# Lengthening the gather pipeline by one step across ScalarE, TensorE and VectorE (stage lags, tile-register lookahead, accumulate lag equal to BPI)

A Trainium2 kernel in raw Bass, reviewed for correctness before it was run.

## The reference

~~~python
import numpy as np
import jax
import jax.numpy as jnp
def _softmax(x, axis=-1):
    return jax.nn.softmax(x, axis=axis)
def _gelu(x):
    return jax.nn.gelu(x, approximate=True)
def _silu(x):
    return jax.nn.silu(x)
def _sigmoid(x):
    return jax.nn.sigmoid(x)
def _layernorm(x, axis=-1, eps=1e-05):
    m = jnp.mean(x, axis=axis, keepdims=True)
    v = jnp.var(x, axis=axis, keepdims=True)
    return (x - m) / jnp.sqrt(v + eps)
def _scatter_add(tgt, idx, src, axis=0):
    return tgt.at[idx].add(src)
def _segment_sum(src, seg, n):
    return jax.ops.segment_sum(src, seg, n)
kernel_name = 'mk_gnn_resnorm_d1_gnn_r8_f53b0b'
def setup_inputs(seed: int=0):
    np.random.seed(seed)
    _w = jnp.asarray
    def _rec_inputs():
        import jax
        import jax.numpy as jnp
        _gk = jax.random.key(seed)
        x = -0.0001006 + 1 * jax.random.normal(jax.random.fold_in(_gk, 1), (6250, 96), jnp.float32)
        src = jax.random.randint(jax.random.fold_in(_gk, 2), (200000,), 0, 6250, jnp.int32)
        dst = jnp.minimum((6250 * jax.random.uniform(jax.random.fold_in(_gk, 3), (200000,)) ** 2.0).astype(jnp.int32), 49999)
        _o = jnp.argsort(dst, stable=True)
        src = src[_o]
        dst = dst[_o]
        return (x, src, dst)
    x, src, dst = _rec_inputs()
    def _L0_gnn_setup():
        import jax, jax.numpy as jnp
        import numpy as np
        N_NODES = 6250
        N_EDGES = 100000
        D_MODEL = 96
        HEADS = 4
        key = jax.random.key(seed)
        ks = jax.random.split(key, 6)
        scale = 1.0 / np.sqrt(D_MODEL)
        return {'embeds': jax.random.normal(ks[0], (N_NODES, D_MODEL), dtype=jnp.float32), 'qW': jax.random.normal(ks[1], (D_MODEL, D_MODEL), dtype=jnp.float32) * scale, 'kW': jax.random.normal(ks[2], (D_MODEL, D_MODEL), dtype=jnp.float32) * scale, 'vW': jax.random.normal(ks[3], (D_MODEL, D_MODEL), dtype=jnp.float32) * scale, 'rows': jax.random.randint(ks[4], (N_EDGES,), 0, N_NODES, dtype=jnp.int32), 'cols': jax.random.randint(ks[5], (N_EDGES,), 0, N_NODES, dtype=jnp.int32)}
    _L0_gnn_all = _L0_gnn_setup()
    _L0_gnn_in = {k: v for k, v in _L0_gnn_all.items() if k in ('qW', 'kW', 'vW')}
    del _L0_gnn_all
    return {'x': x, 'src': src, 'dst': dst, 'L0_gnn_qW': _L0_gnn_in['qW'], 'L0_gnn_kW': _L0_gnn_in['kW'], 'L0_gnn_vW': _L0_gnn_in['vW']}
def reference(x, src, dst, L0_gnn_qW, L0_gnn_kW, L0_gnn_vW):
    import jax
    import jax.numpy as jnp
    def _L0_gnn_ref(embeds, qW, kW, vW, rows, cols):
        import jax, jax.numpy as jnp
        import numpy as np
        N_NODES = 6250
        N_EDGES = 100000
        D_MODEL = 96
        HEADS = 4
        nvar, d = embeds.shape
        dh = d // HEADS
        e = rows.shape[0]
        q = (embeds[rows] @ qW).reshape(e, HEADS, dh)
        k = (embeds[cols] @ kW).reshape(e, HEADS, dh)
        v = (embeds[cols] @ vW).reshape(e, HEADS, dh)
        scores = jnp.clip(jnp.einsum('ehd,ehd->eh', q, k), -10.0, 10.0)
        exp_s = jnp.exp(scores)
        norms = jax.ops.segment_sum(exp_s, rows, num_segments=nvar)[rows]
        w = exp_s / (norms + 1e-08)
        res = jax.ops.segment_sum(w[:, :, None] * v, rows, num_segments=nvar).reshape(nvar, d)
        return embeds + res
    x = _layernorm(x + _L0_gnn_ref(x, L0_gnn_qW, L0_gnn_kW, L0_gnn_vW, src, dst), axis=-1)
    return x
_drawn_inputs = setup_inputs
def setup_inputs(seed=0):
    import zlib
    import numpy as np
    out = dict(_drawn_inputs(seed))
    spreads = {}
    factors = {}
    for name, (base, spread) in spreads.items():
        noise = np.random.default_rng([zlib.crc32(name.encode()), seed]).standard_normal(out[name].shape)
        drawn = base * np.exp(spread * noise) if base else spread * noise
        out[name] = jnp.asarray(drawn.astype(out[name].dtype))
    for name, factor in factors.items():
        out[name] = (out[name] * factor).astype(out[name].dtype)
    return out
~~~

## The kernel before

This version passed the check below.

Parts that the change does not touch are left out, as marked.

~~~python
from contextlib import ExitStack
import concourse.bass as bass
from concourse import mybir
ALU = mybir.AluOpType
ACT = mybir.ActivationFunctionType
AX = mybir.AxisListType
F32 = mybir.dt.float32
BF16 = mybir.dt.bfloat16
I32 = mybir.dt.int32
U32 = mybir.dt.uint32
P = 128
HEADS = 4
CLIP = 10.0
EPS_W = 1e-8
EPS_LN = 1e-5
ROWS_IT = 16
GROUP = 8
UNIT = 4
PARTS = (32, 34, 32)
BPI = 6
TURN = 7
TSLOT = 4
BLK = 4
WROW = 196
TAG = 192
def timetable(parts, gathers, tables):
# ... lines 27 to 29 left out
    early = max(parts[0] // 2, pairs - parts[0])
    before = [(None, None, i if i < early else None, i if i < tables else None)
              for i in range(max(early, tables))]
    rows, gather = [], 0
    for p, n in enumerate(parts):
        for i in range(n):
            this = gather if gather < gstart[p] else None
            rank = early + i if p == 0 and early + i < pairs else None
            rows.append((start[p] + i, this, rank, None))
            gather += this is not None
    rows += [(None, j, None, None) for j in range(gather, gstart[-1])]
    return before, rows
def segments(rows, alone, begins):
    runs = []
    for row in rows:
        last = runs[-1][-1] if runs else None
        if (last and not (alone(row) or alone(last) or begins(row))
                and all((a is None) == (b is None) and (a is None or b == a + 1) for a, b in zip(last, row))):
            runs[-1].append(row)
        else:
            runs.append([row])
    return [(r[0], len(r)) for r in runs]
def gnn_program(nc, x, src, dst, wq, wk, wv, out):
    N, D = x.shape
    E = src.shape[0]
    DH = D // HEADS
    NPART = len(PARTS)
    NT = -(-N // P)
    NB = NT + 1
    FULL_NT = N // P
    NREST = N - FULL_NT * P
    NTAB = (NT + 1) * P
    EIT = ROWS_IT * P
    ITERS = sum(PARTS)
    IT0 = [sum(PARTS[:p]) for p in range(NPART)]
    EFULL = E // EIT
    EREST = E - EFULL * EIT
    BROWS = BLK * P
    GITERS = [-(-(n * EIT // BROWS + NT) // BPI) for n in PARTS]
    J0 = [sum(GITERS[:p]) for p in range(NPART)]
    JS = sum(GITERS)
    NBLK = JS * BPI
    SORTED = NBLK * BROWS
    GROUPS = ROWS_IT // GROUP
    BATCHES = 2 * GROUPS
    UNITS = ROWS_IT // UNIT
    PAIRS = ROWS_IT // 2
    KVS = 3
    STEPS = max(BPI, UNITS + 2, BATCHES + 1)
    FAR = 1 << 20
    AW = D + HEADS
# ... lines 81 to 83 left out
    CHUNKS = [(NT * c // 4, NT * (c + 1) // 4) for c in range(4)]
    TI = FULL_NT // TSLOT
    before, rows = timetable(PARTS, GITERS, TI)
    kv3 = nc.dram_tensor("kv3_table", (NTAB, 3 * 2 * D), BF16).ap()
    rows_dram = nc.dram_tensor("sorted_rows", (SORTED, WROW), F32).ap()
    base_tmp = nc.dram_tensor("base_tmp", (ITERS, GROUPS), I32).ap()
    over_tmp = nc.dram_tensor("over_tmp", (ITERS, 1), F32).ap()
    with ExitStack() as ctx:
        def sb(name, shape, dt):
            return ctx.enter_context(nc.sbuf_tensor(name, shape, dt))
        def sem(name):
            return ctx.enter_context(nc.semaphore(name))
# ... lines 96 to 108 left out
        q3 = sb("q3", [P, NT + 1, 3, D], BF16)
        acc = sb("acc", [P, NT + 1, AW], F32)
        x_all = sb("x_all", [P, NT, D], F32)
        src_i = sb("src_i", [P, ITERS, ROWS_IT], I32)
# ... lines 113 to 146 left out
        WORK = 15800
        work = sb("work", [P, WORK], F32)
        def share(at, shape, dt):
            n = 1
            for d in shape:
                n *= d
            words = n // 2 if dt == BF16 else n
            assert at + words <= WORK
            v = work[:, at:at + words]
            v = v if dt == F32 else v.bitcast(dt)
            if len(shape) == 1:
                return v, at + words
# ... lines 159 to 179 left out
        score, at = share(at, [BPI, BLK * HEADS], F32)
        clipped, at = share(at, [BPI, BLK, HEADS], F32)
        msg, at = share(at, [BPI, BLK, AW], F32)
        sq_all, at = share(0, [NT, D], F32)
        inv, at = share(at, [NT, HEADS], F32)
        stat, at = share(at, [5, NT], F32)
        def ps(name, shape):
            return ctx.enter_context(nc.psum_tensor(name, shape, F32))
# ... lines 188 to 193 left out
        turned = turn_bank[:, 0:BLK * P // 2].bitcast(BF16).rearrange("p (b n) -> p b n", b=BLK)
        sums = sum_bank[:, 0:AW]
        picked_q = q_bank[:, 0:BLK * D].rearrange("p (b d) -> p b d", b=BLK)
        ranks = [b[:, 0:NB * GROUP] for b in (rank_bank, q_bank)]
# ... lines 198 to 256 left out
        qk_made = sems("qk_made", BPI)
        score_made = sem("score_made")
        clip_made = sems("clip_made", BPI)
        exp_made = sems("exp_made", BPI)
        msg_made = sems("msg_made", BPI)
        sum_made = sems("sum_made", BPI)
# ... lines 263 to 267 left out
        NCONST = 21
        def lagged(s, lag, j, j1, drain=False):
            if s >= lag:
                return None if drain or s - lag >= BPI else (s - lag, j1)
            return None if isinstance(j, int) and j == 0 else (s - lag + BPI, j)
        def one_free(eng, sem_list, k, j, j1):
            if k:
                eng.wait_ge(sem_list[k - 1], j1)
            elif not (isinstance(j, int) and j == 0):
                eng.wait_ge(sem_list[-1], j)
# ... lines 278 to 282 left out
        def plus(eng, v, by):
            return v + by if isinstance(v, int) else eng.snap(v + by)
        def times(eng, v, by, more=0):
            return v * by + more if isinstance(v, int) else eng.snap(v * by + more)
        def loop(eng, n, emit):
            emit(0)
            with eng.Fori(0, n - 1) as i:
                emit(eng.snap(i + 1))
        COUNTED = ITERS * GROUPS
# ... lines 292 to 295 left out
        def run(eng, rows, emit, enter=None, begins=begins):
            for first, n in segments(rows, alone, begins):
                if enter:
                    enter(*first)
                if n == 1:
                    emit(*first)
                else:
                    with eng.Fori(0, n) as i:
                        emit(*(None if v is None else eng.snap(i + v) for v in first))
        def words(eng, regs, table, at, top):
            eng.reg_load(regs, table[0:1, bass.ds(at, len(regs))])
            return [eng.snap(x, min_val=0, max_val=top) for x in regs]
        def first_tiles(eng, regs, lag):
            eng.reg_load(regs[lag:], tile_i[0:1, 0:BPI - lag])
        def next_tiles(eng, regs, j, lag):
            eng.reg_load(regs, tile_i[0:1, bass.ds(times(eng, j, BPI, BPI - lag), BPI)])
        block = ctx.enter_context(nc.Block())
        @block.gpsimd
        def _(pool):
# ... lines 315 to 364 left out
            COUNTS = 3
# ... lines 366 to 403 left out
        def _(sp):
# ... lines 405 to 421 left out
            def outs(j):
                for s in range(TSLOT):
                    sp.wait_ge(low_made, times(sp, j, TSLOT, s + 1))
                    table_rows(bass.ds(j * (TSLOT * P) + s * P, P), parts3[:, s], table_out)
            def features(j):
# ... lines 427 to 436 left out
            def features_and_tails(j):
                features(j)
                if isinstance(j, int):
                    sp.wait_ge(consts, NCONST)
                    sp.wait_ge(tables_made, 1)
                pad_tails(times(sp, j, TSLOT), tail_regs[0:TSLOT], 0)
            loop(sp, TI, features_and_tails)
            pad_tails(FULL_NT, tail_regs[0:1], 0)
# ... lines 445 to 454 left out
            def with_tails(row):
# ... lines 456 to 459 left out
                n = it - IT0[p]
                return it, j, (p + 1) * TURN + n if p + 1 < NPART and n < TURN else None
            sp.wait_ge(table_out, 16 * FULL_NT)
            sp.wait_ge(rest_out, 32)
# ... lines 464 to 472 left out
            def emit(it, j, n):
# ... lines 474 to 494 left out
                if n is not None:
                    pad_tails(times(sp, n, TURN), tail_regs, part[0])
            sp_rows = [with_tails(row) for row in rows]
            run(sp, sp_rows, emit, enter,
# ... lines 499 to 508 left out
        def _(act):
# ... lines 510 to 516 left out
            def high(s, j, n, parts):
                act.wait_ge(proj_made, times(act, j, TSLOT, s + 1))
                act.activation(parts[0:n, 0, :], proj_ps[s][0:n, :], ACT.Copy).then_inc(high_made, 1)
            def keep_q(s, j, n, parts, to):
                act.wait_ge(low_made, times(act, j, TSLOT, s + 1))
                act.activation(to, parts[0:n, :, 2 * D:3 * D], ACT.Copy).then_inc(q_kept, 1)
            def enter(it, j, r, t):
# ... lines 524 to 531 left out
            def emit(it, j, r, t, drain=False):
                if it is not None:
                    it1, it64 = plus(act, it, 1), times(act, it, 16 * UNIT)
                    here = bass.ds(it, 1)
                if j is not None:
                    j1, j16 = plus(act, j, 1), times(act, j, 16, 16)
                for s in range(STEPS):
                    if t is not None:
                        if s == 1:
                            act.wait_ge(xT_made, plus(act, t, 1))
                            act.activation(xT[0:D], xT_ps, ACT.Copy).then_inc(xT_kept, 1)
                        if s == 2:
                            if not isinstance(t, int):
                                act.wait_ge(table_out, times(act, t, 16 * TSLOT))
                            for q in range(TSLOT):
                                high(q, t, P, parts3[:, q])
                        if s == 4:
                            for q in range(TSLOT):
                                keep_q(q, t, P, parts3[:, q],
                                       q3[:, bass.ds(times(act, t, TSLOT, q), 1), :, :].rearrange("p o a d -> p (o a) d"))
                    if j is not None:
                        if at := lagged(s, 0, j, j1, drain):
                            k, n = at
                            act.wait_ge(blk_in[k], j16)
                            act.activation(tags[:, k, :].unsqueeze(2), blk[:, k, :, TAG:TAG + 1], ACT.Copy
                                           ).then_inc(tag_made[k], 1)
                    if it is not None and s in (1, 3):
                        g = s // 2
                        cols = slice(g * GROUP, (g + 1) * GROUP)
                        if not (isinstance(it, int) and it == 0):
                            act.wait_ge(scattered[2 * g], it64)
                            act.wait_ge(scattered[2 * g + 1], it64)
                        act.activation(place_now[:, cols], place[:, here, cols].rearrange("p a b -> p (a b)"),
                                       ACT.Copy).then_inc(tags_made[g], 1)
                        act.activation(payload[:, cols, TAG:TAG + 1].rearrange("p a b -> p (a b)"),
                                       src_node[:, here, cols].rearrange("p a b -> p (a b)"), ACT.Copy
                                       ).then_inc(tags_made[g], 1)
                    if j is not None:
                        if at := lagged(s, 1, j, j1, drain):
                            k, n = at
                            act.wait_ge(turned_made[k], n)
                            act.activation(hot_T[:, k], turned, ACT.Copy).then_inc(hotT_made[k], 1)
                        if at := lagged(s, 3, j, j1, drain):
                            k, n = at
                            act.wait_ge(clip_made[k], n)
                            act.activation(msg[:, k, :, D:AW], clipped[:, k], ACT.Exp).then_inc(exp_made[k], 1)
                        if at := lagged(s, 1, j, j1, drain):
                            k, n = at
                            act.wait_ge(hot_made[k], n)
                            act.activation(hot_f[:, k], hot[:, k].rearrange("p n b -> p b n"), ACT.Copy)
                    if it is not None and 2 <= s <= UNITS + 1:
                        for n in (2 * s - 4, 2 * s - 3):
                            act.wait_ge(kv_made[n], it1)
                            act.activation(payload[:, 2 * n:2 * n + 2, 0:2 * D],
                                           kv_bank[n % KVS][:, 0:4 * D].rearrange("p (b d) -> p b d", b=2),
                                           ACT.Copy).then_inc(payload_made[n], 1)
                    if it is not None and s < UNITS:
                        act.wait_ge(spread_rows[s], it1)
                        slot_free(act, pick_made, s, 2, it, it1)
                        act.activation(dst_rows[:, s % 2], rows_bank[:], ACT.Copy).then_inc(rows_kept[s], 1)
            run(act, before + rows, emit, enter)
            emit(None, JS, None, None, drain=True)
            for c, (lo, hi) in enumerate(CHUNKS):
                act.wait_ge(centered, c + 1)
                act.activation(sq_all[:, lo:hi, :], acc[:, lo:hi, 0:D], ACT.Square).then_inc(square_made, 1)
            act.wait_ge(centered, len(CHUNKS) + 1)
            act.activation(stat[:, 3, :], stat[:, 2, :], ACT.Sqrt).then_inc(square_made, 1)
        @block.tensor
        def _(pe):
            pe.wait_ge(consts, NCONST)
            pe.wait_ge(edges_f, 2)
            for n in range(2 * ROWS_IT):
# ... lines 604 to 614 left out
                with pe.Fori(0, PARTS[p] // 2) as i:
                    for q in range(4):
                        pe.wait_ge(hits_made, pe.snap(i * 4 + (4 * pairs[0] + q + 1)))
                        pe.matmul(hist, ones_b[:], hits[:, q].rearrange("p t c -> p (t c)"),
                                  start=False, stop=False).then_inc(count_used, 1)
                pairs[0] += PARTS[p] // 2
                pe.matmul(hist, ones_b[:], zeros_b[:, 0:NB * GROUP], start=False, stop=True
                          ).then_inc(hist_made, 1)
            pe.wait_ge(tiles_made, 1)
            for c in range(2 * NPART):
                mm = pe.matmul(tile_ps[c // 2][:, (c % 2) * P:(c % 2 + 1) * P], tile_of[:, c:c + 1], ident_f[:],
                               start=True, stop=True)
            mm.then_inc(tilerow_made, 1)
            pe.wait_ge(tables_made, 1)
            pe.wait_ge(loads, 48)
            def turn(s, n, last):
                mm = pe.transpose(xT_ps[:, s, 0:n], x_in[0:n, s, :], ident_f[0:n, 0:n])
                if last:
                    mm.then_inc(xT_made, 1)
            def project(s, j, n):
                if not (isinstance(j, int) and j == 0):
                    pe.wait_ge(split_step, times(pe, j, 2 * TSLOT, s + 1 - 2 * TSLOT))
                pe.matmul(proj_ps[s][0:n, :], xT[0:D, s, 0:n], weights[:], start=True, stop=True
                          ).then_inc(proj_made, 1)
            pe.wait_ge(local_made, GROUPS)
            LQ = 2
            tile_regs = [pe.alloc_register(f"tile{k}") for k in range(BPI)]
            part = [0]
            def enter(it, j, r, t):
                if r is not None and 2 * r in IT0:
                    part[0] = IT0.index(2 * r)
                if it == 0:
                    pe.wait_ge(xT_kept, TI)
                    pe.wait_ge(x_loaded, 16 * (FULL_NT + 1))
                    turn(0, NREST, True)
                    pe.wait_ge(xT_kept, TI + 1)
                    project(0, TI, NREST)
                    pe.wait_ge(split_step, 2 * FULL_NT + 2)
                    pe.wait_ge(q_kept, FULL_NT + 1)
                if j == 0:
                    pe.wait_ge(masked_made, ITERS * GROUPS)
                    pe.wait_ge(carry_made, ITERS * GROUPS + NPART)
                    first_tiles(pe, tile_regs, LQ)
            def emit(it, j, r, t, drain=False):
                if it is not None:
                    it1, it16 = plus(pe, it, 1), times(pe, it, 16, 16)
                    sel = ident_b[0:ITERS, bass.ds(it, 1)].to_broadcast([ITERS, P])
                if j is not None:
                    j1 = plus(pe, j, 1)
                def total(h):
                    pe.wait_ge(hits_made, times(pe, r, BATCHES, COUNTED + h + 1))
                    pe.wait_ge(carry_made, times(pe, r, BATCHES, h + part[0] + 1))
                    for c in range(GROUP):
                        mm = pe.matmul(totals, ones_b[:], hits[:, h, :, c:c + 1].rearrange("p t c -> p (t c)"),
                                       start=(c == 0), stop=(c == GROUP - 1))
                    mm.then_inc(totals_made, 1)
                def rank(h):
                    now = hits[:, h]
                    to = ranks[h % 2].rearrange("p (t c) -> p t c", c=GROUP)
                    if h >= 2 or not isinstance(r, int) or r:
                        pe.wait_ge(masked_made, times(pe, r, BATCHES, h - 1))
                    pe.matmul(to, below_b[:], now, start=True, stop=False)
                    for c in range(GROUP - 1):
                        pe.matmul(to[:, :, c + 1:], ones_b[:],
                                  now[:, :, c:c + 1].to_broadcast([P, NB, GROUP - 1 - c]),
                                  start=False, stop=False)
                    pe.matmul(to, ident_f[:], carry[:, h].unsqueeze(2).to_broadcast([P, NB, GROUP]),
                              start=False, stop=True).then_inc(ranks_made, 1)
                for s in range(STEPS):
                    if t is not None and s == 0:
                        if not isinstance(t, int):
                            pe.wait_ge(xT_kept, t)
                        pe.wait_ge(x_loaded, times(pe, t, 16 * TSLOT, 16 * TSLOT))
                        for q in range(TSLOT):
                            turn(q, P, q == TSLOT - 1)
                    if t is not None and s == 1:
                        pe.wait_ge(xT_kept, plus(pe, t, 1))
                        for q in range(TSLOT):
                            project(q, t, P)
                    if j is not None:
                        if at := lagged(s, 2, j, j1, drain):
                            k, n = at
                            pe.wait_ge(hotT_made[k], n)
                            one_free(pe, qk_made, k, j, n)
                            tile = pe.snap(tile_regs[s], min_val=0, max_val=NT)
                            for b in range(BLK):
                                for a in range(3):
                                    mm = pe.matmul(picked_q[:, b, :], hot_T[:, k, b, :],
                                                   q3[:, bass.ds(tile, 1), a, :].rearrange("p a d -> p (a d)"),
                                                   start=(a == 0), stop=(a == 2))
                            mm.then_inc(q_made[k], 1)
                        if s == BPI - 1 and not drain:
                            next_tiles(pe, tile_regs, j, LQ)
                        if at := lagged(s, 1, j, j1, drain):
                            k, n = at
                            pe.wait_ge(hot_made[k], n)
                            one_free(pe, hotT_made, k, j, n)
                            for b in range(BLK):
                                mm = pe.transpose(turned[:, b, :], hot[:, k, :, b], ident_b[:])
                            mm.then_inc(turned_made[k], 1)
                    if it is not None and s < UNITS:
                        u = s
                        slot_free(pe, rows_kept, u, 1, it, it1)
                        pe.matmul(rows_bank[:], sel,
                                  dst_local[0:ITERS, UNIT * u:UNIT * (u + 1), :].rearrange("p a b -> p (a b)"),
                                  start=True, stop=True).then_inc(spread_rows[u], 1)
                    if it is not None and 2 <= s <= UNITS + 1:
                        u = s - 2
                        pe.wait_ge(pick_made[u], it1)
                        if u % 2 == 0:
                            pe.wait_ge(window_in[u // 2], it16)
                        for n in (2 * u, 2 * u + 1):
                            slot_free(pe, payload_made, n, KVS, it, it1)
                            for k in range(2):
                                to = kv_bank[n % KVS][:, k * 2 * D:(k + 1) * 2 * D]
                                row = (n % 2) * 2 + k
                                for a in range(3):
                                    mm = pe.matmul(to, pick[:, u % 2, row * P:(row + 1) * P],
                                                   window[:, u // 2, a, :], start=(a == 0), stop=(a == 2))
                            mm.then_inc(kv_made[n], 1)
                    if r is not None and 1 <= s <= BATCHES:
                        total(s - 1)
                        rank(s - 1)
                    if j is not None:
                        if at := lagged(s, 4, j, j1, drain):
                            k, n = at
                            pe.wait_ge(msg_made[k], n)
                            one_free(pe, acc_made, k, j, n)
                            for b in range(BLK):
                                mm = pe.matmul(sums, hot_f[:, k, b, :], msg[:, k, b, :],
                                               start=(b == 0), stop=(b == BLK - 1))
                            mm.then_inc(sum_made[k], 1)
            run(pe, before + rows, emit, enter)
            emit(None, JS, None, None, drain=True)
        @block.vector
        def _(dve):
            step = [0]
            def link(ins):
                step[0] += 1
                ins.then_inc(dve_step, 1)
                dve.wait_ge(dve_step, step[0])
            dve.memset(edge_i, NT * P).then_inc(edge_pads, 1)
            dve.memset(dest_i, N - 1).then_inc(edge_pads, 1)
            dve.wait_ge(edges_in, 64)
            dve.tensor_copy(edge_f[0:ITERS], edge_i[0:ITERS]).then_inc(edges_f, 1)
            dve.tensor_copy(dest_f[0:ITERS], dest_i[0:ITERS]).then_inc(edges_f, 1)
            dve.wait_ge(edges_f, 2)
            grouped = dest_f[0:ITERS].rearrange("p (g e) -> p g e", g=GROUPS)
            link(dve.tensor_reduce(span[0:ITERS, 0, :], grouped, AX.X, ALU.min))
            link(dve.tensor_reduce(span[0:ITERS, 1, :], grouped, AX.X, ALU.max))
# ... lines 765 to 789 left out
            for p in range(NPART):
# ... lines 791 to 796 left out
                if p == 0:
                    pair(0, fresh=True)
                    with dve.Fori(1, PARTS[p] // 2) as i:
                        pair(i)
                else:
                    with dve.Fori(0, PARTS[p] // 2) as i:
                        pair(i)
# ... lines 804 to 824 left out
                link(ins)
                link(dve.tensor_scalar(tail_i[0:1, p * NT:(p + 1) * NT], block_end[0:1, p, :],
                                       float(J0[p] * BPI - 1), None, ALU.add))
            dve.wait_ge(tilerow_made, 1)
            for p in range(NPART):
                link(dve.tensor_copy(tile_f[0:1, J0[p] * BPI:(J0[p] + GITERS[p]) * BPI],
                                     tile_ps[p][:, 0:GITERS[p] * BPI]))
            dve.wait_ge(consts, NCONST + 1)
            link(dve.tensor_copy(tile_i[:, 0:NBLK], tile_f[0:1]))
            link(dve.tensor_scalar(live_f[0:1], tile_f[0:1], float(NT), None, ALU.is_lt))
            link(dve.tensor_tensor(start_f[0:1], blk_iota[0:1], live_f[0:1], ALU.mult))
            link(dve.tensor_copy(start_i[:], start_f[0:1]))
            dve.sem_inc(tables_made, 1)
            def first_rest(s, made, n, parts):
                dve.wait_ge(proj_made, made)
                dve.wait_ge(high_made, made)
                dve.tensor_tensor(rest[0:n, s, :], proj_ps[s][0:n, :], parts[0:n, 0, :], ALU.subtract
                                  ).then_inc(split_step, 1)
            def second(s, done, n, parts):
                dve.wait_ge(split_step, done)
                dve.tensor_copy(parts[0:n, 1, :], rest[0:n, s, :]).then_inc(split_step, 1)
            def third(s, done, n, parts):
                dve.wait_ge(split_step, done)
                dve.tensor_tensor(parts[0:n, 2, :], rest[0:n, s, :], parts[0:n, 1, :], ALU.subtract
                                  ).then_inc(low_made, 1)
            LA = 5
            acc_regs = [dve.alloc_register(f"tile{k}") for k in range(BPI)]
            part = [0]
            def enter(it, j, r, t):
                if it == 0:
                    first_rest(0, FULL_NT + 1, NREST, last3)
                    second(0, 2 * FULL_NT + 1, NREST, last3)
                    third(0, 2 * FULL_NT + 2, NREST, last3)
                if r is not None and 2 * r in IT0:
                    part[0] = IT0.index(2 * r)
                    if part[0]:
                        dve.wait_ge(carry_made, BATCHES * r + part[0])
                    dve.tensor_copy(carry[:, 0], base[:, part[0], :]).then_inc(carry_made, 1)
                if j == 0:
                    first_tiles(dve, acc_regs, LA)
            def emit(it, j, r, t, drain=False):
                if it is not None:
                    it1 = plus(dve, it, 1)
                if j is not None:
                    j1 = plus(dve, j, 1)
                def batch(h):
                    return times(dve, r, 2, h // GROUPS)
                def add_totals(h):
                    dve.wait_ge(totals_made, times(dve, r, BATCHES, h + 1))
                    dve.wait_ge(carry_made, times(dve, r, BATCHES, h + part[0] + 1))
                    dve.tensor_tensor(carry[:, (h + 1) % BATCHES], carry[:, h], totals, ALU.add
                                      ).then_inc(carry_made, 1)
                def mask(h):
                    dve.wait_ge(ranks_made, times(dve, r, BATCHES, h + 1))
                    if h >= 2 or not isinstance(r, int) or r:
                        dve.wait_ge(place_made, times(dve, r, BATCHES, h - 1))
                    dve.tensor_tensor(masked[:, h % 2].rearrange("p t c -> p (t c)"), ranks[h % 2],
                                      hits[:, h].rearrange("p t c -> p (t c)"), ALU.mult).then_inc(masked_made, 1)
                def places(h):
                    g = h % GROUPS
                    dve.wait_ge(masked_made, times(dve, r, BATCHES, h + 1))
                    dve.tensor_reduce(place[:, bass.ds(batch(h), 1), g * GROUP:(g + 1) * GROUP]
                                      .rearrange("p a c -> p (a c)"),
                                      masked[:, h % 2].rearrange("p t c -> p c t"), AX.X, ALU.add
                                      ).then_inc(place_made, 1)
                for s in range(STEPS):
                    if r is not None:
                        for h in ((0, 1), (2,), (3,))[s] if s < 3 else ():
                            hit(h, batch(h), h % GROUPS)
                        if 1 <= s <= BATCHES:
                            add_totals(s - 1)
                    if t is not None:
                        if s == 2:
                            for q in range(TSLOT):
                                first_rest(q, times(dve, t, TSLOT, q + 1), P, parts3[:, q])
                        if s == 3:
                            for q in range(TSLOT):
                                second(q, times(dve, t, 2 * TSLOT, q + 1), P, parts3[:, q])
                        if s == 4:
                            for q in range(TSLOT):
                                third(q, times(dve, t, 2 * TSLOT, TSLOT + q + 1), P, parts3[:, q])
                    if j is not None:
                        if at := lagged(s, LA, j, j1, drain):
                            k, n = at
                            dve.wait_ge(sum_made[k], n)
                            one_free(dve, acc_made, k, j, n)
                            tile = dve.snap(acc_regs[s], min_val=0, max_val=NT)
                            now = acc[:, bass.ds(tile, 1), :].rearrange("p a d -> p (a d)")
                            dve.tensor_tensor(now, now, sums, ALU.add).then_inc(acc_made[k], 1)
                        if s == BPI - 1 and not drain:
                            next_tiles(dve, acc_regs, j, LA)
                    if j is not None and (at := lagged(s, 1, j, j1, drain)):
                        k, n = at
                        dve.wait_ge(tag_made[k], n)
                        dve.tensor_tensor(hot[:, k], tags[:, k, :].unsqueeze(1).to_broadcast([P, P, BLK]),
                                          node_row[:], ALU.is_equal).then_inc(hot_made[k], 1)
                    if j is not None:
                        if at := lagged(s, 3, j, j1, drain):
                            k, n = at
                            dve.wait_ge(score_made, times(dve, j, BPI, k + 1 if s >= 3 else k + 1 - BPI))
                            dve.tensor_scalar(clipped[:, k].rearrange("p b h -> p (b h)"), score[:, k], -CLIP, CLIP,
                                              ALU.max, ALU.min).then_inc(clip_made[k], 1)
                        if at := lagged(s, 2, j, j1, drain):
                            k, n = at
                            dve.wait_ge(q_made[k], n)
                            dve.tensor_tensor(qk[:, k], picked_q, blk[:, k, :, 0:D], ALU.mult
                                              ).then_inc(qk_made[k], 1)
                    if it is not None and 1 <= s <= UNITS:
                        u = s - 1
                        dve.wait_ge(rows_kept[u], it1)
                        slot_free(dve, kv_made[1::2], u, 2, it, it1)
                        dve.tensor_scalar(pick[:, u % 2], dst_rows[:, u % 2], node_col[:, 0:1], None, ALU.is_equal
                                          ).then_inc(pick_made[u], 1)
                    if j is not None:
                        if at := lagged(s, 3, j, j1, drain):
                            k, n = at
                            dve.wait_ge(exp_made[k], n)
                            dve.tensor_tensor(
                                msg[:, k, :, 0:D].rearrange("p b (h f) -> p b h f", h=HEADS),
                                blk[:, k, :, D:2 * D].rearrange("p b (h f) -> p b h f", h=HEADS),
                                msg[:, k, :, D:AW].unsqueeze(3).to_broadcast([P, BLK, HEADS, DH]),
                                ALU.mult).then_inc(msg_made[k], 1)
                        if at := lagged(s, 2, j, j1, drain):
                            k, n = at
                            dve.wait_ge(qk_made[k], n)
                            dve.tensor_reduce(score[:, k], qk[:, k].rearrange("p b (h f) -> p (b h) f", h=HEADS),
                                              AX.X, ALU.add).then_inc(score_made, 1)
                    if r is not None:
                        if 2 <= s <= BATCHES + 1:
                            mask(s - 2)
                        if 3 <= s <= BATCHES + 2:
                            places(s - 3)
                if r is not None:
                    for h in range(STEPS - 3, BATCHES):
                        places(h)
            run(dve, before + rows, emit, enter)
            emit(None, JS, None, None, drain=True)
            dve.wait_ge(acc_made[BPI - 1], JS)
            link(dve.tensor_scalar(inv, acc[:, 0:NT, D:AW], EPS_W, None, ALU.add))
            link(dve.reciprocal(inv, inv))
            dve.wait_ge(loads, 48 + 32)
            for lo, hi in CHUNKS:
                y = acc[:, lo:hi, 0:D]
                y4 = y.rearrange("p t (h f) -> p t h f", h=HEADS)
                link(dve.tensor_tensor(y4, y4, inv[:, lo:hi].unsqueeze(3).to_broadcast([P, hi - lo, HEADS, DH]),
                                        ALU.mult))
                link(dve.scalar_tensor_tensor(y, x_all[:, lo:hi, :], 2.0, y, ALU.mult, ALU.add))
                link(dve.tensor_reduce(stat[:, 0, lo:hi], y, AX.X, ALU.add))
# ... lines 973 to 986 left out
_INS = ["x", "src", "dst", "L0_gnn_qW", "L0_gnn_kW", "L0_gnn_vW"]
def kernel(**inputs):
# ... lines 989 to 993 left out
    for name in _INS:
        a = np.ascontiguousarray(inputs[name])
        arrays[f"in_{name}"] = a
        args.append(nc.dram_tensor(f"in_{name}", a.shape, mybir.dt.from_np(a.dtype), kind="ExternalInput").ap())
    x, src, dst, wq, wk, wv = args
    out = nc.dram_tensor("out", arrays["in_x"].shape, F32, kind="ExternalOutput").ap()
# ... lines 1000 to 1003 left out
~~~

## The change

The change spreads the per-block attention chain over one more step, so that engines wait less on work issued in the same step. The one-hot transpose moves to lag 2, the query pick and score to lag 3, clip, exp and message to lag 4, the segment-sum matmul to lag 5 and the accumulate to lag `BPI`. The exp is issued earlier in its ScalarE step. With the accumulate a whole trip behind, one `next_tiles` load per trip supplies its registers, so the initial `first_tiles` load on VectorE is dropped.

~~~diff
--- before.py
+++ after.py
@@ -554,8 +554,12 @@
                             k, n = at
                             act.wait_ge(blk_in[k], j16)
                             act.activation(tags[:, k, :].unsqueeze(2), blk[:, k, :, TAG:TAG + 1], ACT.Copy
                                            ).then_inc(tag_made[k], 1)
+                        if at := lagged(s, 4, j, j1, drain):
+                            k, n = at
+                            act.wait_ge(clip_made[k], n)
+                            act.activation(msg[:, k, :, D:AW], clipped[:, k], ACT.Exp).then_inc(exp_made[k], 1)
                     if it is not None and s in (1, 3):
                         g = s // 2
                         cols = slice(g * GROUP, (g + 1) * GROUP)
                         if not (isinstance(it, int) and it == 0):
@@ -566,17 +570,13 @@
                         act.activation(payload[:, cols, TAG:TAG + 1].rearrange("p a b -> p (a b)"),
                                        src_node[:, here, cols].rearrange("p a b -> p (a b)"), ACT.Copy
                                        ).then_inc(tags_made[g], 1)
                     if j is not None:
-                        if at := lagged(s, 1, j, j1, drain):
+                        if at := lagged(s, 2, j, j1, drain):
                             k, n = at
                             act.wait_ge(turned_made[k], n)
                             act.activation(hot_T[:, k], turned, ACT.Copy).then_inc(hotT_made[k], 1)
-                        if at := lagged(s, 3, j, j1, drain):
-                            k, n = at
-                            act.wait_ge(clip_made[k], n)
-                            act.activation(msg[:, k, :, D:AW], clipped[:, k], ACT.Exp).then_inc(exp_made[k], 1)
-                        if at := lagged(s, 1, j, j1, drain):
+                        if at := lagged(s, 2, j, j1, drain):
                             k, n = at
                             act.wait_ge(hot_made[k], n)
                             act.activation(hot_f[:, k], hot[:, k].rearrange("p n b -> p b n"), ACT.Copy)
                     if it is not None and 2 <= s <= UNITS + 1:
@@ -636,9 +636,9 @@
                     pe.wait_ge(split_step, times(pe, j, 2 * TSLOT, s + 1 - 2 * TSLOT))
                 pe.matmul(proj_ps[s][0:n, :], xT[0:D, s, 0:n], weights[:], start=True, stop=True
                           ).then_inc(proj_made, 1)
             pe.wait_ge(local_made, GROUPS)
-            LQ = 2
+            LQ = 3
             tile_regs = [pe.alloc_register(f"tile{k}") for k in range(BPI)]
             part = [0]
             def enter(it, j, r, t):
                 if r is not None and 2 * r in IT0:
@@ -691,9 +691,9 @@
                         pe.wait_ge(xT_kept, plus(pe, t, 1))
                         for q in range(TSLOT):
                             project(q, t, P)
                     if j is not None:
-                        if at := lagged(s, 2, j, j1, drain):
+                        if at := lagged(s, 3, j, j1, drain):
                             k, n = at
                             pe.wait_ge(hotT_made[k], n)
                             one_free(pe, qk_made, k, j, n)
                             tile = pe.snap(tile_regs[s], min_val=0, max_val=NT)
@@ -704,9 +704,9 @@
                                                    start=(a == 0), stop=(a == 2))
                             mm.then_inc(q_made[k], 1)
                         if s == BPI - 1 and not drain:
                             next_tiles(pe, tile_regs, j, LQ)
-                        if at := lagged(s, 1, j, j1, drain):
+                        if at := lagged(s, 2, j, j1, drain):
                             k, n = at
                             pe.wait_ge(hot_made[k], n)
                             one_free(pe, hotT_made, k, j, n)
                             for b in range(BLK):
@@ -735,9 +735,9 @@
                     if r is not None and 1 <= s <= BATCHES:
                         total(s - 1)
                         rank(s - 1)
                     if j is not None:
-                        if at := lagged(s, 4, j, j1, drain):
+                        if at := lagged(s, 5, j, j1, drain):
                             k, n = at
                             pe.wait_ge(msg_made[k], n)
                             one_free(pe, acc_made, k, j, n)
                             for b in range(BLK):
@@ -846,9 +846,9 @@
             def third(s, done, n, parts):
                 dve.wait_ge(split_step, done)
                 dve.tensor_tensor(parts[0:n, 2, :], rest[0:n, s, :], parts[0:n, 1, :], ALU.subtract
                                   ).then_inc(low_made, 1)
-            LA = 5
+            LA = BPI
             acc_regs = [dve.alloc_register(f"tile{k}") for k in range(BPI)]
             part = [0]
             def enter(it, j, r, t):
                 if it == 0:
@@ -859,10 +859,8 @@
                     part[0] = IT0.index(2 * r)
                     if part[0]:
                         dve.wait_ge(carry_made, BATCHES * r + part[0])
                     dve.tensor_copy(carry[:, 0], base[:, part[0], :]).then_inc(carry_made, 1)
-                if j == 0:
-                    first_tiles(dve, acc_regs, LA)
             def emit(it, j, r, t, drain=False):
                 if it is not None:
                     it1 = plus(dve, it, 1)
                 if j is not None:
@@ -918,14 +916,14 @@
                         dve.wait_ge(tag_made[k], n)
                         dve.tensor_tensor(hot[:, k], tags[:, k, :].unsqueeze(1).to_broadcast([P, P, BLK]),
                                           node_row[:], ALU.is_equal).then_inc(hot_made[k], 1)
                     if j is not None:
-                        if at := lagged(s, 3, j, j1, drain):
-                            k, n = at
-                            dve.wait_ge(score_made, times(dve, j, BPI, k + 1 if s >= 3 else k + 1 - BPI))
+                        if at := lagged(s, 4, j, j1, drain):
+                            k, n = at
+                            dve.wait_ge(score_made, times(dve, j, BPI, k + 1 if s >= 4 else k + 1 - BPI))
                             dve.tensor_scalar(clipped[:, k].rearrange("p b h -> p (b h)"), score[:, k], -CLIP, CLIP,
                                               ALU.max, ALU.min).then_inc(clip_made[k], 1)
-                        if at := lagged(s, 2, j, j1, drain):
+                        if at := lagged(s, 3, j, j1, drain):
                             k, n = at
                             dve.wait_ge(q_made[k], n)
                             dve.tensor_tensor(qk[:, k], picked_q, blk[:, k, :, 0:D], ALU.mult
                                               ).then_inc(qk_made[k], 1)
@@ -935,17 +933,17 @@
                         slot_free(dve, kv_made[1::2], u, 2, it, it1)
                         dve.tensor_scalar(pick[:, u % 2], dst_rows[:, u % 2], node_col[:, 0:1], None, ALU.is_equal
                                           ).then_inc(pick_made[u], 1)
                     if j is not None:
-                        if at := lagged(s, 3, j, j1, drain):
+                        if at := lagged(s, 4, j, j1, drain):
                             k, n = at
                             dve.wait_ge(exp_made[k], n)
                             dve.tensor_tensor(
                                 msg[:, k, :, 0:D].rearrange("p b (h f) -> p b h f", h=HEADS),
                                 blk[:, k, :, D:2 * D].rearrange("p b (h f) -> p b h f", h=HEADS),
                                 msg[:, k, :, D:AW].unsqueeze(3).to_broadcast([P, BLK, HEADS, DH]),
                                 ALU.mult).then_inc(msg_made[k], 1)
-                        if at := lagged(s, 2, j, j1, drain):
+                        if at := lagged(s, 3, j, j1, drain):
                             k, n = at
                             dve.wait_ge(qk_made[k], n)
                             dve.tensor_reduce(score[:, k], qk[:, k].rearrange("p b (h f) -> p (b h) f", h=HEADS),
                                               AX.X, ALU.add).then_inc(score_made, 1)
~~~

## The check

The check is the build for the chip, then a run in the instruction-level simulator with its race detector on. The run must end, and the outputs must be finite and agree with the reference within bounds. The ways it can end:

A. it passes
B. a data race: two accesses to the same memory (SBUF, PSUM or DRAM) that nothing orders, a PSUM bank conflict among them
C. a semaphore race: a wait that different increments can meet, or an increment or clear that is not ordered with a wait and can change what the wait sees
D. deadlock or hang: instructions wait on each other for ever, whether the build finds the cycle, the simulator stops, or the run times out
E. NaN or inf turns up in an output or on the way
F. wrong values: finite, but they differ from the reference by more than the check allows
G. a read of memory that was never written or still holds another tile's data, or an access out of bounds
H. the build refuses the kernel: no space, an operand or instruction that the hardware rules do not allow, or a check of the builder such as low-precision accumulation
I. the chip stops the program with an error

## The review, before the run

Constants: `BPI` = 6 and `STEPS` = 6. `GITERS` is 30, 31, 30, so `JS` = 91. Block b, counted in steps, now runs as follows:
- tag on ACT at b, hot on DVE at b+1
- transpose, hot_T and hot_f at b+2
- q, qk and score at b+3
- clip, exp and msg at b+4
- sum on PE at b+5, acc on DVE at b+6

**Least trusted: the accumulate with `LA = BPI`.** For every s in 0..5, `s >= lag` is now false, so `lagged` returns `(s - lag + BPI, j)` = `(s, j)`. Trip j therefore accumulates blocks 0..5 of trip j-1, and trip 0 accumulates nothing.

The guard is `one_free(dve, acc_made, k, j, n)`. For k = 0 it ignores n and runs `eng.wait_ge(sem_list[-1], j)`. That assumes block 0 always comes from the current trip j (s >= lag, n = j1), so that its predecessor is block 5 of trip j-1. This holds for any lag up to 5. At lag 6, block 0 belongs to trip j-1 and its predecessor is block 5 of trip j-2, so the right count would be j-1.

Numbers at trip j = 1, s = 0:
- `at` = (0, 1). `sum_made[0] >= 1` is met by PE's sum at trip 0, s = 5.
- The next wait is `acc_made[5] >= 1`. `acc_made[5]` has one producer, `.then_inc(acc_made[k], 1)` with k = 5.
- That instruction first issues at trip 1, s = 5, later in the same DVE stream. The count is 0.

The Trainium skill's PSUM page states that the VectorE queue is strict FIFO, so the later add cannot pass the wait. DVE waits on its own future increment.

PE follows: its sum of block 1 at trip 1, s = 0 needs `acc_made[0] >= 1`, which the blocked add would give. ACT and the final `dve.wait_ge(acc_made[BPI - 1], JS)` cannot proceed either.

With the old `LA = 5`, block 0 came at s = 5 with n = j1. Block 5 of trip j-1 was accumulated at s = 4 of the same trip, so the wait on j was met.

**Other `one_free` users.**
- q (lag 3, `qk_made`), transpose (lag 2, `hotT_made`) and sum (lag 5, `acc_made`) all meet k = 0 at s = lag, so their count j is right.
- PE's sum of block 0 at s = 5 waits for block 5's add at DVE s = 5 of the same trip. That add needs only the PE sum of s = 4, so it makes no cycle.

**Tile registers.**
- DVE's `next_tiles` at s = 5 loads `tile_i[6j .. 6j+5]`, used in trip j+1 as `acc_regs[s]`. This is correct, and dropping `first_tiles` is sound.
- PE with `LQ = 3` preloads `regs[3:]` with blocks 0..2, then loads from 6j+3. This is correct and reaches less far past `NBLK` than before.

**Score count.** `k + 1 if s >= 4 else k + 1 - BPI` matches lag 4.

**Slot reuse.**
- `hot` and `hot_f`: DVE's acc of b precedes hot of b+6, and it waited on `sum_made`. Safe.
- `hot_f` has no increment of its own. ACT's exp of the same block is issued two steps later, and `exp_made` carries the order to DVE and PE. Safe.
- `msg`: exp of b+6 follows a clip that comes after acc of b. Safe.
- `hot_T`, `tags`, `clipped` and `score` stay ordered by `turned_made`, `hot_made` and `exp_made`.
- `picked_q`, `turned` and `sums` keep their single-buffer guards.

**Same-step order.** Exp now needs only that step's clip, which needs the previous step's score. No PE work before it needs a later ACT operation of the same step, so the move adds no cycle.

**Hidden loads.** The code that refills `blk` is not shown. A slot's last reader, msg, is one step later, which would be a second hazard only if all six block loads precede the first window load. The stall above does not depend on it.

Numerics, shapes and dtypes are unchanged. The stall comes before any slot is reused by a second accumulate.

Chances: A 2%, B 2%, C 1%, D 93%, E 0%, F 1%, G 1%, H 0%, I 0%.

Forecast: D.

## The result

The version deadlocked.

~~~text
DeadlockException: Deadlock detected!
simulate(): machine quiescent with 24 timeline(s) still parked — deadlock:
  core 0 I-151: parked on SemWait { wait: SyncWait { sync_type: semaphore, id: 168, ant_name: Some("tags_made0"), wait_mode: sem_ge_reg, wait_value: None, wait_reg: Some("Pool_tmp_147") }, receive_overhead_ns: 8 }
  core 0 I-1842: parked on SemWait { wait: SyncWait { sync_type: semaphore, id: 222, ant_name: Some("clip_made2"), wait_mode: sem_ge_reg, wait_value: None, wait_reg: Some("Activation_tmp_1833") }, receive_overhead_ns: 8 }
  core 0 I-1844: parked on DeviceAcquire { device: Engine { engine: Activation, component: WAIT_STAGE }, role: OTHER, parts: DeviceParts { mask: 65535, mode: 0 } }
  core 0 I-1846: parked on DeviceAcquire { device: Engine { engine: Activation, component: WAIT_STAGE }, role: OTHER, parts: DeviceParts { mask: 65535, mode: 0 } }
  core 0 I-1848: parked on DeviceAcquire { device: Engine { engine: Activation, component: WAIT_STAGE }, role: OTHER, parts: DeviceParts { mask: 65535, mode: 0 } }
  core 0 I-3640: parked on DeviceAcquire { device: Engine { engine: PE, component: WAIT_STAGE }, role: OTHER, parts: DeviceParts { mask: 65535, mode: 0 } }
  core 0 I-3640: parked on SemWait { wait: SyncWait { sync_type: semaphore, id: 244, ant_name: Some("acc_made0"), wait_mode: sem_ge_reg, wait_value: None, wait_reg: Some("PE_tmp_3588") }, receive_overhead_ns: 29 }
  core 0 I-3641: parked on DeviceAcquire { device: Engine { engine: PE, component: WAIT_STAGE }, role: OTHER, parts: DeviceParts { mask: 65535, mode: 0 } }
  core 0 I-3642: parked on DeviceAcquire { device: Engine { engine: PE, component: WAIT_STAGE }, role: OTHER, parts: DeviceParts { mask: 65535, mode: 0 } }
  core 0 I-3643: parked on DeviceAcquire { device: Engine { engine: PE, component: WAIT_STAGE }, role: OTHER, parts: DeviceParts { mask: 65535, mode: 0 } }
  core 0 I-3645: parked on DeviceAcquire { device: Engine { engine: PE, component: WAIT_STAGE }, role: OTHER, parts: DeviceParts { mask: 65535, mode: 0 } }
  core 0 I-6758: parked on SemWait { wait: SyncWait { sync_type: semaphore, id: 234, ant_name: Some("msg_made2"), wait_mode: sem_ge_reg, wait_value: None, wait_reg: Some("SP_tmp_1060") }, receive_overhead_ns: 0 }
  core 0 I-6986: parked on SemWait { wait: SyncWait { sync_type: semaphore, id: 249, ant_name: Some("acc_made5"), wait_mode: sem_ge_reg, wait_value: None, wait_reg: Some("DVE_tmp_5969") }, receive_overhead_ns: 11 }
  Core 0: DVE waits for an instruction of its own.
  The program has branches, so an instruction said to be still to come may never run.
[cut]
~~~

## The repair

A later version passed the same check. Against the failing version:

~~~diff
--- before.py
+++ after.py
@@ -899,19 +899,20 @@
                             for q in range(TSLOT):
                                 second(q, times(dve, t, 2 * TSLOT, q + 1), P, parts3[:, q])
                         if s == 4:
                             for q in range(TSLOT):
                                 third(q, times(dve, t, 2 * TSLOT, TSLOT + q + 1), P, parts3[:, q])
                     if j is not None:
                         if at := lagged(s, LA, j, j1, drain):
                             k, n = at
                             dve.wait_ge(sum_made[k], n)
-                            one_free(dve, acc_made, k, j, n)
+                            if k:
+                                dve.wait_ge(acc_made[k - 1], n)
                             tile = dve.snap(acc_regs[s], min_val=0, max_val=NT)
                             now = acc[:, bass.ds(tile, 1), :].rearrange("p a d -> p (a d)")
                             dve.tensor_tensor(now, now, sums, ALU.add).then_inc(acc_made[k], 1)
                         if s == BPI - 1 and not drain:
                             next_tiles(dve, acc_regs, j, LA)
                     if j is not None and (at := lagged(s, 1, j, j1, drain)):
                         k, n = at
                         dve.wait_ge(tag_made[k], n)
                         dve.tensor_tensor(hot[:, k], tags[:, k, :].unsqueeze(1).to_broadcast([P, P, BLK]),
@@ -946,18 +947,20 @@
                             k, n = at
                             dve.wait_ge(qk_made[k], n)
                             dve.tensor_reduce(score[:, k], qk[:, k].rearrange("p b (h f) -> p (b h) f", h=HEADS),
                                               AX.X, ALU.add).then_inc(score_made, 1)
                     if r is not None:
                         if 2 <= s <= BATCHES + 1:
                             mask(s - 2)
                         if 3 <= s <= BATCHES + 2:
                             places(s - 3)
+                if j is not None and not drain and not isinstance(j, int):
+                    dve.wait_ge(acc_made[BPI - 1], j)
                 if r is not None:
                     for h in range(STEPS - 3, BATCHES):
                         places(h)
             run(dve, before + rows, emit, enter)
             emit(None, JS, None, None, drain=True)
             dve.wait_ge(acc_made[BPI - 1], JS)
             link(dve.tensor_scalar(inv, acc[:, 0:NT, D:AW], EPS_W, None, ALU.add))
             link(dve.reciprocal(inv, inv))
             dve.wait_ge(loads, 48 + 32)
~~~

## Which parts matter

Each of these was run through the same check:

- only the part of the repair at lines 908 to 908 (from `one_free(dve, acc_made, k, j, n)`) of the failing version: passed the check
- only the part of the repair at lines 955 to 955 (from `if r is not None:`) of the failing version: deadlocked, as before

## Why

**The fault.** The change sets `LA = BPI`, that is 6, and leaves `one_free(dve, acc_made, k, j, n)` as it was. With `STEPS` = 6, the test `s >= lag` in `lagged` is now never true for the accumulate. From trip 1 on it returns `(s - lag + BPI, j)`, which is `(s, j)`, so trip j accumulates the six blocks of trip j-1. Trip 0 accumulates nothing.

For k = 0, `one_free` does not use its last argument. It runs `eng.wait_ge(sem_list[-1], j)`, here `acc_made[5] >= j`. That fits `LA = 5`: block 0 came at s = 5, after block 5 of the trip before had been added at s = 4. With lag 6 the add before block 0 is block 5 of trip j-2, which was issued in trip j-1. By then `acc_made[5]` stands at j-1.

**The order of events at trip 1.** In the DVE code the waiter comes first: s = 0, k = 0, waiting for `acc_made[5] >= 1`. The only printed instruction that raises `acc_made[5]` is the add with `.then_inc(acc_made[k], 1)` at k = 5. It stands later in the same stream, at s = 5 of the same trip. The count is 0, so DVE waits for an instruction it has not reached. The message shows a DVE wait on `acc_made5` and says "DVE waits for an instruction of its own."

The other printed waits fit s = 0 of that trip:
- PE waits on `acc_made0`. Its sum of block 1 (lag 5, s = 0) needs the add of block 0, which stands behind DVE's wait.
- ACT waits on `clip_made2`. Exp at lag 4 and s = 0 takes k = 2, and DVE's clip stands after the accumulate in the same step.
- SP waits on `msg_made2`, which DVE also raises after the accumulate.
- Pool waits on `tags_made0`, which ACT raises at s = 1 and has not reached.

**The repair.** Replacing line 908 with `if k:` and `dve.wait_ge(acc_made[k - 1], n)` is the cure; alone, it passed the check. Block 0 no longer waits on a later increment. For k > 0 the wait is unchanged.

The repair does not drop the order between block 5's add and the next block 0's add, which may touch the same accumulator tile. PE's sum of block 0 still runs `one_free(pe, acc_made, k, j, n)` at lag 5, where k = 0 correctly waits for block 5's add of that trip. DVE's `dve.wait_ge(sum_made[k], n)` for block 0 then comes after that sum. The chain runs from add 5 through PE's sum 0 to add 0.

The wait added at the end of `emit`, `dve.wait_ge(acc_made[BPI - 1], j)`, states the same order once per trip and can be met there, since s = 5 is already issued. Alone, it deadlocked as before, because trip 1 never gets that far. The check does not need it beside the first part.

The other lag changes, `LQ = 3` and the dropped `first_tiles` stay in the version that passed and are not at fault.

**Not settled.** The message prints neither the register's value nor the semaphore's count, so the trip number comes from the code. The predicate `alone` is left out. A corrected count of j-1 in place of no wait is not run.

## On a chip

Yes, a chip would hang too: VectorE would wait on a semaphore that only its own later instruction raises. This rests on the code and on the Trainium skill's page "Debugging Trainium Hangs", which gives unsatisfiable semaphore waits as a cause of kernel hangs; no chip run is shown.

## The review in hindsight

The review named the line, the count and the outcome. The deciding step was to ask what `one_free` takes for granted at k = 0: "That assumes block 0 always comes from the current trip j (s >= lag, n = j1)". It then put `LA = BPI` into `lagged`, saw that the condition no longer holds, and counted `acc_made[5]` as 0 against a wait for 1 at trip 1, s = 0.

Its prediction for PE, "needs `acc_made[0] >= 1`", names the semaphore of the PE wait that the simulator printed; the value was not printed. It also checked the other users of `one_free`, including PE's use of `acc_made` at lag 5, and cleared them rightly. That PE wait also orders block 5's add before the next block 0's add in the version with only line 908 repaired.

The doubt it left open, "Hidden loads", is closed as far as this check goes: the version with only line 908 repaired passed.

## What to carry to other kernels

When a pipeline lag grows to the full trip length, recheck every helper that picks a semaphore count from the trip number. A branch that used to be taken may never be taken again, and index 0 may now belong to the trip before. For each wait on a semaphore that only the waiting engine raises, find the instruction that gives the last needed increment and check that the engine issues it before the wait, trip by trip, starting with the first trip that does real work.
